# A change to a kernel

A Trainium2 kernel in raw Bass. Each change is traced through the code before it is run; then its result is given, and at the end why.

## The inputs

From the reference program:

~~~python
kernel_name = 'mk_sandwich_d1_jaxref_r8_24f7d8'
_drawn_inputs = setup_inputs
def setup_inputs(seed: int=0):
    np.random.seed(seed)
    _w = jnp.asarray
    def _L0_attn_setup():
        import jax, jax.numpy as jnp
        import numpy as np
        DILATION_RATE = 4
        SEGMENT_SIZE = 64
        key = jax.random.key(seed)
        x = jax.random.normal(key, (4, 1024, 128), dtype=jnp.float32)
        return {'x': x}
    _L0_attn_in = _L0_attn_setup()
    def _L0_ffn_setup():
        import math
        import jax, jax.numpy as jnp
        import numpy as np
        B, T, D, H, E, K, S = (4, 512, 128, 256, 16, 2, 2)
        ROUTE_SCALE = 1.0
        def _swiglu(x, w1, w3, w2):
            return jax.nn.silu(x @ w1) * (x @ w3) @ w2
        key = jax.random.key(seed)
        ks = jax.random.split(key, 9)
        s = 0.02
        return {'x': jax.random.normal(ks[0], (B, T, D), jnp.float32), 'gate_w': jax.random.normal(ks[1], (D, E), jnp.float32) * s, 'gate_b': jnp.zeros((E,), jnp.float32), 'ew1': jax.random.normal(ks[2], (E, D, H), jnp.float32) * s, 'ew3': jax.random.normal(ks[3], (E, D, H), jnp.float32) * s, 'ew2': jax.random.normal(ks[4], (E, H, D), jnp.float32) * s, 'sw1': jax.random.normal(ks[5], (S, D, H), jnp.float32) * s, 'sw3': jax.random.normal(ks[6], (S, D, H), jnp.float32) * s, 'sw2': jax.random.normal(ks[7], (S, H, D), jnp.float32) * s}
    _L0_ffn_in = _L0_ffn_setup()
    _d = {'L0_attn_x': _L0_attn_in['x'], 'L0_ffn_gate_w': _L0_ffn_in['gate_w'], 'L0_ffn_gate_b': _L0_ffn_in['gate_b'], 'L0_ffn_ew1': _L0_ffn_in['ew1'], 'L0_ffn_ew3': _L0_ffn_in['ew3'], 'L0_ffn_ew2': _L0_ffn_in['ew2'], 'L0_ffn_sw1': _L0_ffn_in['sw1'], 'L0_ffn_sw3': _L0_ffn_in['sw3'], 'L0_ffn_sw2': _L0_ffn_in['sw2']}
    _x0 = _d['L0_attn_x']
    _d['L0_attn_x'] = jax.random.normal(jax.random.fold_in(jax.random.key(seed), 1), (4, 512, 128), dtype=_x0.dtype)
    del _x0
    return _d
def setup_inputs(seed=0):
    import zlib
    import numpy as np
    out = dict(_drawn_inputs(seed))
    spreads = {'L0_ffn_gate_b': (0.0, 0.1)}
    factors = {}
    for name, (base, spread) in spreads.items():
        noise = np.random.default_rng([zlib.crc32(name.encode()), seed]).standard_normal(out[name].shape)
        drawn = base * np.exp(spread * noise) if base else spread * noise
        out[name] = jnp.asarray(drawn.astype(out[name].dtype))
    for name, factor in factors.items():
        out[name] = (out[name] * factor).astype(out[name].dtype)
    return out
~~~

## The kernel

This version passes the check below.

~~~python
from contextlib import ExitStack
import concourse.bass as bass
import numpy as np
from concourse import mybir
B, T, D, E, H, S = 4, 512, 128, 16, 256, 2
N = B * T
NT = N // 128
CAP = 320
CH = 8
CW = N // CH
HB = H // 128
SLOT_ROWS = (128, 128, 64)
HW = 132
EPS = 1e-5
UNASSIGNED = -1.0e38
ROUNDS = 8
SU = S * HB
ZEROED = 64
AHEAD = 4
BY_SCALAR = 2
START = 4
C_ID, C_BLOCK, C_BEFORE, C_DELTA = 0, 128, 256, 384
C_IOTA = 512
C_CAND = C_IOTA + 384
C_STEP = C_CAND + 3 * (2 * ROUNDS)
C_FIRST = C_STEP + 2 * ROUNDS
C_EIX = C_FIRST + 3
C_PLACE = C_EIX + E
C_SPREAD = C_PLACE + 1
C_SLOT = C_SPREAD + E
C_GBASE = C_SLOT + 3
C_CBASE = C_GBASE + 1
C_PAD = C_CBASE + 1
C_ALL = C_PAD + HW
def constants():
    c = np.zeros((128, C_ALL), np.float32)
    p = np.arange(128)
    c[:, C_ID:C_ID + 128] = np.eye(128)
    same = p[:, None] // CH == p[None, :] // CH
    c[:, C_BLOCK:C_BLOCK + 128] = same
    c[:, C_BEFORE:C_BEFORE + 128] = same & (p[:, None] < p[None, :])
    c[:, C_DELTA:C_DELTA + 128] = np.eye(128) - np.eye(128, k=1)
    c[:, C_IOTA:C_IOTA + 384] = np.arange(384)
    for k in range(2 * ROUNDS):
        c[:, C_STEP + k] = 4 ** (ROUNDS - 1 - k % ROUNDS) * (65536 if k < ROUNDS else 1)
    for half_ in range(2):
        for k in range(ROUNDS):
            r = half_ * ROUNDS + k
            following = c[0, C_STEP + r + 1] * np.arange(1, 4) if k < ROUNDS - 1 else np.zeros(3)
            c[:, C_CAND + 3 * r:C_CAND + 3 * r + 3] = following - c[0, C_STEP + r]
    c[:, C_FIRST:C_FIRST + 3] = 4 ** (ROUNDS - 1) * np.arange(1, 4)
    c[:, C_EIX:C_EIX + E] = np.arange(E)
    c[:, C_PLACE] = p // CH + 1
    c[:, C_SPREAD:C_SPREAD + E] = p[:, None] == CH * np.arange(E)
    for k in range(3):
        c[:, C_SLOT + k] = p + 128 * k
    c[:, C_GBASE] = CAP * (p // CH)
    c[:, C_CBASE] = CW * (p % CH)
    c[:, C_PAD + D] = -1.0
    return c
def build(nc, x, gate_w, gate_b, ew1, ew3, ew2, sw1, sw3, sw2, consts, out):
    f32, bf16, f16, i32 = mybir.dt.float32, mybir.dt.bfloat16, mybir.dt.float16, mybir.dt.int32
    ALU, ACT, AX = mybir.AluOpType, mybir.ActivationFunctionType, mybir.AxisListType.X
    v, s_, g_ = nc.vector, nc.scalar, nc.gpsimd
    ctx = ExitStack()
    with ctx:
        def sb(name, shape, dt=f32):
            return ctx.enter_context(nc.sbuf_tensor(name, shape, dt))
        def sem(name):
            return ctx.enter_context(nc.semaphore(name))
        htab = nc.dram_tensor("htab", [N + 1, HW], f32).ap()
        ytab = nc.dram_tensor("ytab", [2 * N, D], f32).ap()
        def tiled(ap):
            v = ap.rearrange("(a q rp r2) d -> r2 rp q a d", q=64, rp=2, r2=2)
            return [[v[r2][rp] for rp in range(2)] for r2 in range(2)]
        def tiles(buf):
            v = buf[:, :, :].rearrange("p (a rp) d -> p rp a d", rp=2)
            return [[v[64 * r2:64 * r2 + 64, rp] for rp in range(2)] for r2 in range(2)]
        def move(eng, dst, src, done):
            for r2 in range(2):
                for rp in range(2):
                    eng.dma_start(dst[r2][rp], src[r2][rp]).then_inc(done, 16)
        cst = sb("cst", [128, C_ALL])
        xs_in = sb("x_in", [128, NT, D])
        xn = sb("xn", [128, NT, D + 2])
        xnT = sb("xnT", [128, NT, 128])
        P = sb("P", [128, NT, 128])
        x1 = sb("x1", [128, NT, D])
        h = sb("h", [128, NT, HW])
        hT = sb("hT", [128, NT * 128])
        ones = sb("ones", [128, 2])
        zeros = sb("zeros", [128, 512])
        idle = sb("idle", [128, 512], bf16)
        bn = [sb(f"bn{k}", [128, NT, 6]) for k in range(4)]
        mv = [sb(f"mv{k}", [128, NT, 2]) for k in range(4)]
        var = [sb(f"var{k}", [128, NT]) for k in range(4)]
        rstd = [sb(f"rstd{k}", [128, NT]) for k in range(4)]
        nmean = [sb(f"nmean{k}", [128, NT]) for k in range(4)]
        shift = [sb(f"shift{k}", [128, NT]) for k in range(4)]
        lsum = sb("lsum", [128, NT])
        lsq = sb("lsq", [128, NT])
        half = sb("half", [128, 4])
        lg = sb("lg", [128, NT, E])
        mx = sb("mx", [128, NT])
        ex = sb("ex", [128, NT, E])
        sc = sb("sc", [128, NT, E])
        inv = sb("inv", [128, NT])
        top = sb("top", [128, NT, 8])
        pick = sb("pick", [128, NT, 8], mybir.dt.uint32)
        oh1 = sb("oh1", [128, NT, E])
        oh2 = sb("oh2", [128, NT, E])
        asg = sb("asg", [128, NT, E], bf16)
        bias = sb("bias", [128, E])
        gw = sb("gw", [128, E])
        wmP = sb("wmP", [128, 2, E, CH])
        onesb = sb("onesb", [128, 128], bf16)
        blockb = sb("blockb", [128, 128], bf16)
        beforef = cst[:, C_BEFORE:C_BEFORE + 128]
        deltah = sb("deltah", [128, 128], f16)
        ident = cst[:, C_ID:C_ID + 128]
        act = sb("act", [128, E])
        rank = sb("rank", [128, E])
        used = sb("used", [128, E])
        at_place = sb("at_place", [128, E])
        lval = sb("lval", [128, 1])
        lspread = sb("lspread", [128, E], bf16)
        elist = sb("elist", [128, E])
        e320 = sb("e320", [128, E + AHEAD])
        elist_i = sb("elist_i", [128, E + 1], i32)
        K = sb("K", [128, CW])
        m32 = sb("m32", [128, CW], i32)
        s32 = sb("s32", [128, CW], i32)
        part = sb("part", [128, 2, CW], i32)
        hi = sb("hi", [128, CW])
        lo = sb("lo", [128, CW])
        key2 = sb("key2", [128, CW])
        assigned = sb("assigned", [128, CW])
        junk = sb("junk", [128, 3, CW])
        above = sb("above", [128, CW])
        cand = sb("cand", [128, 3])
        cnt = sb("cnt", [128, 3], bf16)
        step = sb("step", [128, 1])
        moves = sb("moves", [128, 3, 4])
        tot = sb("tot", [128, 2])
        ties = sb("ties", [128, CW])
        aboves = sb("aboves", [128, CW])
        tied = sb("tied", [128, CW])
        rem = sb("rem", [128, 1])
        offs = sb("offs", [128, 2])
        off = sb("off", [128, 1])
        gstart = sb("gstart", [128, 1])
        R = sb("R", [128, CW + 1], f16)
        Dl = sb("Dl", [128, CW + 1], f16)
        w1s = sb("w1s", [128, S, H])
        w3s = sb("w3s", [128, S, H])
        w2s = sb("w2s", [128, S * HB, D])
        w2m = sb("w2m", [128, S * HB, D])
        sil = sb("sil", [128, 2, 512])
        upc = sb("upc", [128, 2, 512])
        gu = sb("gu", [128, 4 * SU, 512])
        ge = sb("ge", [128, 2, 384], f16)
        tokf = sb("tokf", [128, 3 * (E + AHEAD + 1)])
        idx = sb("idx", [128, AHEAD, 3], i32)
        ne1 = sb("ne1", [128, AHEAD, 3])
        dst = sb("dst", [128, AHEAD, 3], i32)
        wdiff = sb("wdiff", [128, AHEAD, 3])
        wslot = sb("wslot", [128, AHEAD, 3])
        xg = sb("xg", [128, AHEAD, 3, HW])
        w1e = sb("w1e", [128, AHEAD, H])
        w3e = sb("w3e", [128, AHEAD, H])
        w2e = sb("w2e", [128, AHEAD, HB, D])
        xgT = sb("xgT", [128, 2, CAP])
        sile = sb("sile", [128, HB, CAP])
        gue = sb("gue", [128, HB, CAP])
        ye = sb("ye", [128, 2, 3, D])
        y = sb("y", [128, 2 * NT, D])
        total = sb("total", [128, NT, D])
        res = xs_in
        bank = [ctx.enter_context(nc.psum_tensor(f"bank{i}", [128, 512], f32)) for i in range(8)]
        P_BANK = ((0, 1, 2), (3, 5, 6))
        G_BANK, U_BANK = (1, 2), (3, 5)
        SG_BANK, SU_BANK = (0, 1), (3, 5)
        GATE_PARTS, GATE_BANK = ((0, 3), (3, 4)), (2, 4)
        SUM_BANK = (4, 0, 7, 1)
        def group(b, last=False):
            return slice(8 * (b % 2) + b // 2, 8 * (b % 2) + 8, 2) if last else slice(4 * b, 4 * b + 4)
        def group_tiles(b, last=False):
            return range(NT)[group(b, last)]
        def attended_pair(t):
            return bank[4 + (t // 2) % 4][:, 0:2 * (D + 2)].rearrange("p (t d) -> p t d", t=2)
        def attended(t):
            return attended_pair(t)[:, t % 2, :]
        def of_slot(ap, j):
            return ap[:, bass.ds(j, 1)]
        def load_x(eng, r2):
            for half_ in range(2):
                a = CH // 2 * half_
                for rp in range(2):
                    eng.dma_start(tiles(xs_in)[r2][rp][:, a:a + CH // 2], tiled(x)[r2][rp][:, a:a + CH // 2]).then_inc(s_x[half_], 16)
        s_id, s_const, s_w, s_bias = sem("identity_loaded"), sem("constants_loaded"), sem("weights_loaded"), sem("bias_loaded")
        s_x = [sem("x_first_half_loaded"), sem("x_second_half_loaded")]
        s_zero, s_pad, s_hw = sem("zeros_set"), sem("pad_row_written"), sem("htab_written")
        s_half, s_set, s_cc = sem("half_set"), sem("fills_set"), sem("constants_cast")
        s_var = [sem(f"var{k}_ready") for k in range(4)]
        s_r = [sem(f"rstd{k}_ready") for k in range(4)]
        s_sh1, s_idle, s_xnv = sem("attn_shift_ready"), sem("idle_set"), sem("xn_by_vector_ready")
        s_hv = sem("last_h_ready")
        s_last = sem("last_tiles_ready")
        s_fin4 = sem("last_result_ready")
        s_xn, s_xt, s_xtc = sem("xn_ready"), sem("x_transposed"), sem("xT_copied")
        s_sc, s_ex, s_pv, s_x1 = sem("scores_ready"), sem("probs_ready"), sem("attn_ready"), sem("x1_ready")
        s_h, s_ht, s_htc, s_lg = sem("h_ready"), sem("h_transposed"), sem("hT_copied"), sem("logits_ready")
        s_lmx, s_gex = sem("logits_centred"), sem("gate_exp_ready")
        s_h1 = sem("choices_in_h")
        s_asg, s_nct = sem("assigned_ready"), sem("expert_counts_ready")
        s_lval, s_spread, s_list = sem("list_values_ready"), sem("list_spread"), sem("list_ready")
        s_wm, s_kt = sem("masked_logits_ready"), sem("expert_major_ready")
        s_cnt, s_tot = sem("counts_ready"), sem("totals_ready")
        s_up, s_sil, s_gu, s_w2m = sem("shared_up_done"), sem("shared_silu_done"), sem("shared_gu_done"), sem("mean_w2_ready")
        s_eq, s_eqt, s_R, s_D, s_Dc = (sem("ties_counted"), sem("tie_totals"), sem("rows_ready"), sem("differences_ready"),
                                       sem("differences_copied"))
        s_ge, s_G, s_tok = sem("slots_compared"), sem("prefix_rows_ready"), sem("tokens_of_slots")
        s_wl = [sem(f"expert_weights{k}_loaded") for k in range(AHEAD)]
        s_gat = [sem(f"rows{k}_gathered") for k in range(AHEAD)]
        s_sct = [sem("rows_scattered_even"), sem("rows_scattered_odd")]
        s_idx, s_dst = sem("index_copied"), sem("destinations_ready")
        s_gt, s_gtc = sem("gathered_transposed"), sem("gathered_T_copied")
        s_eu, s_es, s_eg, s_ed, s_yc = (sem("expert_up_done"), sem("expert_silu_done"), sem("expert_gu_done"),
                                        sem("expert_down_done"), sem("expert_out_copied"))
        s_y1 = sem("expert_first_tile_copied")
        s_yl = [sem("y_of_even_tiles_loaded"), sem("y_of_odd_tiles_loaded")]
        s_y3 = sem("last_choices_added")
        s_sum = sem("result_summed")
        s_n4, s_fin, s_out = sem("result_normed"), sem("result_ready"), sem("out_written")
        s_v, s_dv = sem("vector_step"), sem("vector_end_step")
        counts_from_start = (s_sil, s_gu, s_gt, s_dst, s_yc, s_y1, s_gtc, s_eg, s_ed, s_tok, s_G)
        def places(eng, n, body, start=0):
            def from_(i, k):
                with eng.If(i + k < n):
                    body(i + k, k)
                    if k + 1 < AHEAD:
                        from_(i, k + 1)
            with eng.Fori(start, E - AHEAD + 1 + start, AHEAD) as i:
                from_(i, 0)
        def loaded(j, k):
            return 48 // AHEAD * (j - k) + 48
        def scattered(eng, n):
            eng.wait_ge(s_sct[0], 48 * ((n + 1) // 2) + ZEROED)
            eng.wait_ge(s_sct[1], 48 * (n // 2) + ZEROED)
        def load_results(eng, r2):
            for rp in range(2):
                eng.dma_start(tiles(y)[r2][rp], tiled(ytab[:, :])[r2][rp]).then_inc(s_yl[rp], 16)
        def store(eng, g, r2):
            eng.wait_ge(s_fin, g + 1) if g < B - 1 else eng.wait_ge(s_fin4, 1)
            a = group(g, True).start // 2
            eng.dma_start(tiled(out)[r2][g // 2][:, a:a + 4], tiles(res)[r2][g // 2][:, a:a + 4]).then_inc(s_out, 16)
        def in_use(eng):
            return eng.value_load(elist_i[0:1, E:E + 1], min_val=2, max_val=E)
        block = ctx.enter_context(nc.Block())
        @block.sync
        def _(sp):
            load_x(sp, 0)
            for s in counts_from_start:
                sp.sem_inc(s, START)
            sp.dma_start(cst[:, 128:C_ALL], consts[:, 128:C_ALL]).then_inc(s_const, 16)
            sp.dma_start(gw[:], gate_w).then_inc(s_w, 16)
            sp.dma_start(w1s[:], sw1.rearrange("s d h -> d s h")).then_inc(s_w, 16)
            sp.dma_start(w3s[:], sw3.rearrange("s d h -> d s h")).then_inc(s_w, 16)
            sp.dma_start(w2s[:], sw2.rearrange("s (k p) d -> p (s k) d", p=128)).then_inc(s_w, 16)
            sp.dma_start(bias[:], gate_b.rearrange("(o e) -> o e", o=1).broadcast_to([128, E])).then_inc(s_bias, 16)
            sp.wait_ge(s_const, 16)
            sp.dma_start(htab[N:N + 1, :], cst[0:1, C_PAD:C_PAD + HW]).then_inc(s_pad, 16)
            sp.wait_ge(s_h1, 1)
            move(sp, tiled(htab[0:N, :]), tiles(h), s_hw)
            sp.wait_ge(s_list, 1)
            n = in_use(sp)
            def load_weights(j, k):
                e = sp.value_load(elist_i[0:1, bass.ds(j, 1)], min_val=0, max_val=E - 1)
                sp.wait_ge(s_ed, j + 1 - AHEAD + START)
                sp.dma_start(w1e[:, k], ew1[bass.ds(e, 1)].rearrange("o d h -> d (o h)")).then_inc(s_wl[k], 16)
                sp.dma_start(w3e[:, k], ew3[bass.ds(e, 1)].rearrange("o d h -> d (o h)")).then_inc(s_wl[k], 16)
                sp.dma_start(w2e[:, k], ew2[bass.ds(e, 1)].rearrange("o (k p) d -> p (o k) d", p=128)).then_inc(s_wl[k], 16)
            places(sp, n, load_weights)
            scattered(sp, n)
            load_results(sp, 0)
            for g in range(B - 1):
                store(sp, g, 0), store(sp, g, 1)
            store(sp, B - 1, 0)
            sp.wait_ge(s_out, 128)
        @block.gpsimd
        def _(pool):
            pool.memset(half[:], -0.5).then_inc(s_half, 1)
            pool.memset(zeros[:], 0.0).then_inc(s_zero, 1)
            g_.memset(xn[:, :, D:D + 2], 1.0)
            g_.memset(P[:], 0.0).then_inc(s_set, 1)
            pool.wait_ge(s_half, 1)
            def normalise(k, b, shifted):
                q = group(b, k == 3)
                seen = (3 if k == 3 else 2) * b
                pool.wait_ge(s_var[k], b + 1)
                g_.tensor_tensor(rstd[k][:, q], var[k][:, q], half[:], ALU.pow).then_inc(s_r[k], 1)
                if shifted:
                    pool.wait_ge(s_r[k], seen + 1)
                    g_.tensor_tensor(shift[k][:, q], nmean[k][:, q], rstd[k][:, q], ALU.mult).then_inc(s_r[k], 1)
            for b in range(B):
                normalise(0, b, b < BY_SCALAR)
            for b in range(B + 1):
                if b < B:
                    normalise(1, b, False)
                if b:
                    normalise(2, b - 1, True)
            pool.wait_ge(s_r[1], B)
            g_.tensor_tensor(shift[1][:], mv[1][:, :, 0], rstd[1][:], ALU.mult).then_inc(s_sh1, 1)
            pool.wait_ge(s_const, 16)
            g_.tensor_copy(blockb[:], cst[:, C_BLOCK:C_BLOCK + 128])
            g_.tensor_copy(deltah[:], cst[:, C_DELTA:C_DELTA + 128]).then_inc(s_cc, 1)
            g_.memset(onesb[:], 1.0)
            g_.memset(ones[:], 1.0).then_inc(s_set, 1)
            pool.wait_ge(s_zero, 1)
            for k in range(8):
                pool.dma_start(ytab[N // 4 * k:N // 4 * (k + 1), :].rearrange("(p r) d -> p (r d)", p=128),
                               zeros[:, :]).then_inc(s_sct[k % 2], 16)
            g_.memset(xg[:], 0.0)
            with pool.Fori(0, 4) as c:
                for k in range(SU):
                    pool.wait_ge(s_sil, c * SU + k + 1 + START)
                    g_.tensor_tensor(gu[:, bass.ds(c * SU + k, 1), :].rearrange("p o n -> p (o n)"), sil[:, k % 2], upc[:, k % 2],
                                     ALU.mult).then_inc(s_gu, 1)
            pool.wait_ge(s_sct[1], ZEROED)
            pool.wait_ge(s_pad, 16)
            pool.wait_ge(s_list, 1)
            n = in_use(pool)
            last_token, last_result = pool.to_reg(N), pool.to_reg(2 * N - 1)
            def gather(j, k):
                pool.wait_ge(s_gt, j + 1 - AHEAD + START)
                pool.wait_ge(s_dst, j + 1 - AHEAD + START)
                pool.wait_ge(s_tok, j + 1 + START)
                g_.tensor_copy(idx[:, k], tokf[:, bass.ds(3 * j, 3)]).then_inc(s_idx, 1)
                pool.wait_ge(s_hw, 64)
                pool.wait_ge(s_idx, j + 1)
                for m, rows in enumerate(SLOT_ROWS):
                    g_.indirect_dma_start(
                        out=xg[0:rows, k, m, :], out_offset=None, in_=htab[:, :],
                        in_offset=bass.IndirectOffsetOnAxis(ap=idx[0:rows, k, m:m + 1], axis=0),
                        bounds_check=last_token, oob_is_err=False).then_inc(s_gat[k], 16)
            def scatter(j, k):
                this = pool.compute_val(j + 1 + START)
                pool.wait_ge(s_sct[0], ZEROED)
                pool.wait_ge(s_dst, this)
                pool.wait_ge(s_y1, this)
                for m, rows in enumerate(SLOT_ROWS):
                    if m == 1:
                        pool.wait_ge(s_sct[1], ZEROED)
                        pool.wait_ge(s_yc, this)
                    g_.indirect_dma_start(
                        out=ytab[:, :], out_offset=bass.IndirectOffsetOnAxis(ap=dst[0:rows, k, m:m + 1], axis=0),
                        in_=ye[0:rows, k % 2, m, :], in_offset=None,
                        bounds_check=last_result, oob_is_err=False).then_inc(s_sct[k % 2], 16)
            gather(0, 0), gather(1, 1)
            for k in range(2, AHEAD):
                with pool.If(n > k):
                    gather(k, k)
            with pool.If(n > AHEAD):
                gather(AHEAD, 0)
            def scatter_and_gather(j, k):
                scatter(j, k)
                with pool.If(j + AHEAD + 1 < n):
                    gather(j + AHEAD + 1, (k + 1) % AHEAD)
            places(pool, n, scatter_and_gather)
            for b in range(B):
                normalise(3, b, True)
                q = group(b, True)
                pool.wait_ge(s_r[3], 3 * b + 2)
                g_.tensor_tensor(shift[3][:, q], shift[3][:, q], shift[1][:, q], ALU.subtract).then_inc(s_r[3], 1)
        @block.scalar
        def _(ac):
            load_x(ac, 1)
            ac.dma_start(cst[:, 0:128], consts[:, 0:128]).then_inc(s_id, 16)
            def norm(k, t, dst_, src):
                return s_.activation(dst_, src, ACT.Identity, bias=shift[k][:, t:t + 1], scale=rstd[k][:, t:t + 1])
            def norm_x(b):
                ac.wait_ge(s_r[0], 2 * b + 2)
                for t in range(4 * b, 4 * b + 4):
                    last = norm(0, t, xn[:, t, 0:D], xs_in[:, t, :])
                last.then_inc(s_xn, 1)
            def copy_xT(b):
                ac.wait_ge(s_xt, b + 1)
                s_.activation(xnT[:, 4 * b:4 * b + 4, :], bank[b % 2][:, :], ACT.Identity).then_inc(s_xtc, 1)
            def exponentials(b):
                ac.wait_ge(s_sc, b + 1)
                ac.wait_ge(s_set, 1)
                sc4 = bank[2 + b % 2][:, :].rearrange("p (t k) -> p t k", t=4)
                for r2 in range(2):
                    q = slice(64 * r2, 64 * r2 + 64)
                    s_.activation(P[q, 4 * b:4 * b + 4, q], sc4[q, :, q], ACT.Exp, scale=float(D) ** -0.5).then_inc(s_ex, 1)
            def norm_h(b):
                ac.wait_ge(s_r[2], 2 * b + 2)
                for t in range(4 * b, 4 * b + 4):
                    last = norm(2, t, h[:, t, 0:D], x1[:, t, :])
                last.then_inc(s_h, 1)
            def copy_hT(b):
                ac.wait_ge(s_ht, b + 1)
                s_.activation(hT[:, 512 * b:512 * b + 512], bank[b % 2][:, :], ACT.Identity).then_inc(s_htc, 1)
            norm_x(0), norm_x(1), copy_xT(0), copy_xT(1), exponentials(0), copy_xT(2), exponentials(1)
            copy_xT(3), exponentials(2), exponentials(3)
            def gate_exponentials(part_):
                ac.wait_ge(s_lmx, part_ + 1)
                q = slice(4 * GATE_PARTS[part_][0], 4 * GATE_PARTS[part_][1])
                s_.activation(ex[:, q, :], sc[:, q, :], ACT.Exp).then_inc(s_gex, 1)
            norm_h(0), copy_hT(0), norm_h(1), copy_hT(1)
            ac.wait_ge(s_w, 64)
            s_.activation(w2m[:], w2s[:], ACT.Identity, scale=1.0 / S).then_inc(s_w2m, 1)
            norm_h(2), copy_hT(2)
            gate_exponentials(0), copy_hT(B - 1)
            gate_exponentials(1)
            s_.preload_act_table(ACT.Silu)
            with ac.Fori(0, 4) as c:
                for k in range(SU):
                    ac.wait_ge(s_up, c * SU + k + 1)
                    ac.wait_ge(s_gu, c * SU + k - 1 + START)
                    s_.activation(sil[:, k % 2], bank[SG_BANK[k % 2]][:], ACT.Silu)
                    s_.activation(upc[:, k % 2], bank[SU_BANK[k % 2]][:], ACT.Identity).then_inc(s_sil, 1)
            n = in_use(ac)
            def copy_gathered(j, k):
                ac.wait_ge(s_gt, j + 1 + START)
                s_.activation(xgT[:, k % 2], bank[0][:, 0:CAP], ACT.Identity).then_inc(s_gtc, 1)
            def hidden(j, k):
                for hb in range(HB):
                    ac.wait_ge(s_eu, 2 * j + hb + 1)
                    s_.activation(sile[:, hb], bank[G_BANK[hb]][:, 0:CAP], ACT.Silu).then_inc(s_es, 1)
            def weigh(j, k):
                ac.wait_ge(s_ed, j + 1 + START)
                ac.wait_ge(s_sct[k % 2], 24 * (j - k % 2) + ZEROED)
                ac.wait_ge(s_dst, j + 1 + START)
                for m, rows in enumerate(SLOT_ROWS):
                    last = s_.activation(ye[0:rows, k % 2, m], bank[6][0:rows, 128 * m:128 * m + 128], ACT.Identity,
                                         scale=wslot[0:rows, k, m:m + 1])
                    if m == 0:
                        last.then_inc(s_y1, 1)
                last.then_inc(s_yc, 1)
            copy_gathered(0, 0)
            def expert(j, k):
                hidden(j, k)
                with ac.If(j + 1 < n):
                    copy_gathered(j + 1, (k + 1) % AHEAD)
                weigh(j, k)
            places(ac, n, expert)
            scattered(ac, n)
            load_results(ac, 1)
            for b in range(B - 1):
                ac.wait_ge(s_r[3], 3 * b + 3)
                for i, t in enumerate(group_tiles(b, True)):
                    last = norm(3, t, total[:, t, :], bank[SUM_BANK[b]][:, 128 * i:128 * i + 128])
                last.then_inc(s_n4, 1)
            ac.wait_ge(s_r[3], 3 * B)
            for i, t in enumerate(group_tiles(B - 1, True)):
                ac.wait_ge(s_last, i + 1)
                last = s_.activation(res[:, t, :], total[:, t, :], ACT.Identity, bias=shift[3][:, t:t + 1])
            last.then_inc(s_fin4, 1)
            store(ac, B - 1, 1)
        @block.vector
        def _(dv):
            done = [0]
            def link(ins):
                done[0] += 1
                ins.then_inc(s_v, 1)
                dv.wait_ge(s_v, done[0])
            ended = [0]
            def end_link(ins):
                ended[0] += 1
                ins.then_inc(s_dv, 1)
                dv.wait_ge(s_dv, ended[0])
            def stats(k, b, src):
                for i, t in enumerate(group_tiles(b, k == 3)):
                    last = v.bn_stats(bn[k][:, t, :], src(i, t))
                wait = end_link if k == 3 else link
                wait(last)
                for t in group_tiles(b, k == 3):
                    last = v.bn_aggr(mv[k][:, t, :], bn[k][:, t, :])
                wait(last)
                q = group(b, k == 3)
                if k != 1:
                    v.tensor_scalar(nmean[k][:, q], mv[k][:, q, 0], -1.0, None, ALU.mult)
                    v.tensor_scalar(var[k][:, q], mv[k][:, q, 1], EPS, None, ALU.add).then_inc(s_var[k], 1)
            def be(ap):
                return ap.rearrange("p (o e) -> p o e", o=1).broadcast_to([128, NT, E])
            v.memset(idle[:], 0.0).then_inc(s_idle, 1)
            for b in range(B):
                dv.wait_ge(s_x[b // 2], 64)
                stats(0, b, lambda i, t: xs_in[:, t, :])
            for b in range(BY_SCALAR, B):
                dv.wait_ge(s_r[0], BY_SCALAR + b + 1)
                for t in group_tiles(b):
                    last = v.tensor_scalar(xn[:, t, 0:D], xs_in[:, t, :], mv[0][:, t, 0:1], rstd[0][:, t:t + 1],
                                           ALU.subtract, ALU.mult)
                last.then_inc(s_xnv, 1)
            for b in range(B + 1):
                if b < B:
                    q = group(b)
                    dv.wait_ge(s_pv, b + 1)
                    for t in (4 * b, 4 * b + 2):
                        v.tensor_copy(lsum[:, t:t + 2], attended_pair(t)[:, :, D])
                    stats(1, b, lambda i, t: attended(t)[:, 0:D])
                    link(v.scalar_tensor_tensor(lsq[:, q], lsum[:, q], EPS * 16, lsum[:, q], ALU.mult, ALU.mult))
                    v.tensor_tensor(var[1][:, q], lsq[:, q], mv[1][:, q, 1], ALU.add).then_inc(s_var[1], 1)
                if b:
                    dv.wait_ge(s_r[1], b)
                    for t in group_tiles(b - 1):
                        last = v.scalar_tensor_tensor(x1[:, t, :], attended(t)[:, 0:D], rstd[1][:, t:t + 1], xs_in[:, t, :],
                                                      ALU.mult, ALU.add)
                    last.then_inc(s_x1, 1)
                    dv.wait_ge(s_x1, b)
                    stats(2, b - 1, lambda i, t: x1[:, t, :])
            dv.wait_ge(s_r[2], 2 * B - 1)
            for t in group_tiles(B - 1):
                last = v.tensor_scalar(h[:, t, 0:D], x1[:, t, :], mv[2][:, t, 0:1], rstd[2][:, t:t + 1],
                                       ALU.subtract, ALU.mult)
            last.then_inc(s_hv, 1)
            dv.wait_ge(s_bias, 16)
            for part_, (b0, b1) in enumerate(GATE_PARTS):
                q = slice(4 * b0, 4 * b1)
                nt = 4 * (b1 - b0)
                logits = bank[GATE_BANK[part_]][:, 0:E * nt].rearrange("p (t e) -> p t e", e=E)
                def bc(ap):
                    return ap[:, q].rearrange("p (t o) -> p t o", o=1).broadcast_to([128, nt, E])
                dv.wait_ge(s_lg, b1)
                link(v.tensor_reduce(mx[:, q], logits, AX, ALU.max))
                v.tensor_tensor(sc[:, q, :], logits, bc(mx), ALU.subtract).then_inc(s_lmx, 1)
                v.tensor_copy(lg[:, q, :], logits)
                dv.wait_ge(s_gex, part_ + 1)
                link(v.tensor_reduce(mx[:, q], ex[:, q, :], AX, ALU.add))
                link(v.reciprocal(inv[:, q], mx[:, q]))
                link(v.tensor_tensor(sc[:, q, :], ex[:, q, :], bc(inv), ALU.mult))
                link(v.tensor_tensor(sc[:, q, :], sc[:, q, :],
                                     bias[:].rearrange("p (o e) -> p o e", o=1).broadcast_to([128, nt, E]), ALU.add))
                for t in range(NT)[q]:
                    last = v.max(top[:, t, :], sc[:, t, :])
                link(last)
                for t in range(NT)[q]:
                    last = v.max_index(pick[:, t, :], top[:, t, :], sc[:, t, :])
                link(last)
            dv.wait_ge(s_const, 16)
            eix = be(cst[:, C_EIX:C_EIX + E])
            v.tensor_tensor(oh1[:], eix, pick[:, :, 0:1].broadcast_to([128, NT, E]), ALU.is_equal)
            link(v.tensor_tensor(oh2[:], eix, pick[:, :, 1:2].broadcast_to([128, NT, E]), ALU.is_equal))
            link(v.scalar_tensor_tensor(asg[:], oh1[:], -0.5, oh2[:], ALU.add, ALU.add))
            for rp in range(2):
                last = v.scalar_tensor_tensor(wmP[:, rp, :, :].rearrange("p e c -> p c e"), asg[:, rp::2, :], -2 * UNASSIGNED,
                                              lg[:, rp::2, :], ALU.mult, ALU.min)
            last.then_inc(s_wm, 1)
            v.tensor_tensor(oh1[:], oh1[:], lg[:], ALU.mult)
            link(v.tensor_tensor(oh2[:], oh2[:], lg[:], ALU.mult))
            v.tensor_reduce(h[:, :, D + 1], oh1[:], AX, ALU.add)
            v.tensor_reduce(h[:, :, D + 2], oh2[:], AX, ALU.add)
            v.memset(h[:, :, D + 3], 0.0)
            v.tensor_copy(h[:, :, D], pick[:, :, 0]).then_inc(s_h1, 1)
            dv.wait_ge(s_kt, 1)
            by_token = "p (q rp r2) -> p rp r2 q"
            kt = bank[7][:, 0:CW]
            v.tensor_scalar(K[:, :].rearrange(by_token, rp=2, r2=2), kt.rearrange("p (rp r2 q) -> p rp r2 q", rp=2, r2=2),
                            0.0, None, ALU.add)
            link(v.tensor_scalar(cand[:], cst[:, C_FIRST:C_FIRST + 3], 65536.0, -2147483648.0, ALU.mult, ALU.add))
            link(v.tensor_scalar(m32[:], K[:, :].bitcast(i32), 31, 2147483647, ALU.arith_shift_right, ALU.bitwise_and))
            link(v.tensor_tensor(s32[:], K[:, :].bitcast(i32), m32[:], ALU.bitwise_xor))
            link(v.tensor_scalar(part[:, 0], s32[:], -65536, None, ALU.bitwise_and))
            v.tensor_scalar(part[:, 1], s32[:], 65535, None, ALU.bitwise_and)
            link(v.tensor_copy(hi[:], part[:, 0]))
            start = done[0]
            per_round, between = 3, 6
            def search(half_, key, i, k):
                nth = half_ * ROUNDS + i * 4 + k
                steps = start + nth * per_round + half_ * between
                for m in range(3):
                    last = v.tensor_scalar(junk[:, m], key[:], cand[:, m:m + 1], None, ALU.is_ge, ALU.add,
                                           accum_out=cnt[:, m:m + 1])
                last.then_inc(s_cnt, 1)
                v.tensor_scalar(moves[:, :, 3], cst[:, bass.ds(C_CAND + 3 * nth, 3)], cand[:, 0:1], None,
                                ALU.add)
                v.tensor_copy(step[:], cst[:, bass.ds(C_STEP + nth, 1)]).then_inc(s_v, 1)
                dv.wait_ge(s_v, steps + 1)
                dv.wait_ge(s_tot, nth + 1)
                v.tensor_scalar(moves[:, :, 0:3], bank[6][:, 0:3].rearrange("p (o m) -> p o m", o=1).broadcast_to([128, 3, 3]),
                                float(CAP), step[:, 0:1], ALU.is_ge, ALU.mult).then_inc(s_v, 1)
                dv.wait_ge(s_v, steps + 2)
                v.tensor_reduce(cand[:], moves[:], AX, ALU.add).then_inc(s_v, 1)
                dv.wait_ge(s_v, steps + 3)
            with dv.Fori(0, 2) as i:
                for k in range(4):
                    search(0, hi, i, k)
            done[0] += ROUNDS * per_round
            link(v.tensor_scalar(act[:], bank[6][:, 256:256 + E], 0.5 - N / 2, None, ALU.is_gt))
            v.tensor_tensor(used[:], act[:], cst[:, C_EIX:C_EIX + E], ALU.mult)
            link(v.tensor_tensor_scan(rank[:], ones[:, 0:1].broadcast_to([128, E]), act[:], 0.0, ALU.mult, ALU.add))
            link(v.scalar_tensor_tensor(at_place[:], rank[:], cst[:, C_PLACE:C_PLACE + 1], used[:], ALU.is_equal, ALU.mult,
                                        accum_out=lval[:, 0:1]))
            v.tensor_scalar(lspread[:], cst[:, C_SPREAD:C_SPREAD + E], lval[:, 0:1], None, ALU.mult).then_inc(s_lval, 1)
            link(v.tensor_copy(lo[:], part[:, 1]))
            link(v.scalar_tensor_tensor(key2[:], hi[:], cand[:, 0:1], lo[:], ALU.subtract, ALU.add))
            link(v.tensor_copy(cand[:], cst[:, C_FIRST:C_FIRST + 3]))
            v.tensor_scalar(assigned[:], K[:], UNASSIGNED / 2, None, ALU.is_gt)
            v.tensor_copy(R[:, CW:CW + 1], cst[:, C_CBASE:C_CBASE + 1])
            v.tensor_copy(elist_i[:, E:E + 1], rank[:, E - 1:E])
            dv.wait_ge(s_spread, 1)
            v.tensor_scalar(e320[:, 0:E], bank[6][:, 272:272 + E], float(CAP), None, ALU.mult)
            v.tensor_copy(elist[:], bank[6][:, 272:272 + E])
            v.tensor_copy(elist_i[:, 0:E], bank[6][:, 272:272 + E]).then_inc(s_list, 1)
            assert done[0] == start + ROUNDS * per_round + between, done[0] - start - ROUNDS * per_round
            with dv.Fori(0, 2) as i:
                for k in range(4):
                    search(1, key2, i, k)
            done[0] += ROUNDS * per_round
            v.tensor_scalar(above[:], key2[:], cand[:, 0:1], None, ALU.is_gt, ALU.add, accum_out=tot[:, 0:1])
            v.scalar_tensor_tensor(ties[:], key2[:], cand[:, 0:1], assigned[:], ALU.is_equal, ALU.mult,
                                   accum_out=tot[:, 1:2]).then_inc(s_eq, 1)
            dv.wait_ge(s_eq, 1)
            one = ones[:, 0:1].broadcast_to([128, CW])
            v.tensor_tensor_scan(aboves[:], one, above[:], 0.0, ALU.mult, ALU.add)
            link(v.tensor_tensor_scan(tied[:], one, ties[:], 0.0, ALU.mult, ALU.add))
            dv.wait_ge(s_eqt, 1)
            v.tensor_scalar(rem[:], bank[6][:, 0:1], -1.0, float(CAP), ALU.mult, ALU.add)
            link(v.tensor_copy(offs[:], bank[6][:, 2:4]))
            v.tensor_scalar(off[:], offs[:, 1:2], rem[:, 0:1], offs[:, 0:1], ALU.min, ALU.add)
            link(v.tensor_scalar(tied[:], tied[:], offs[:, 1:2], rem[:, 0:1], ALU.add, ALU.min))
            v.scalar_tensor_tensor(R[:, 0:CW], aboves[:], offs[:, 0:1], tied[:], ALU.add, ALU.add).then_inc(s_R, 1)
            link(v.tensor_tensor(gstart[:], off[:], cst[:, C_GBASE:C_GBASE + 1], ALU.add))
            dv.wait_ge(s_list, 1)
            def compare(j, k):
                dv.wait_ge(s_G, j - 1 + START)
                v.tensor_scalar(ge[:, k], cst[:, C_IOTA:C_IOTA + 384], of_slot(e320, j), gstart[:, 0:1],
                                ALU.add, ALU.is_ge).then_inc(s_ge, 1)
            def tokens(j, k):
                dv.wait_ge(s_G, j + 1 + START)
                dv.wait_ge(s_tok, j + START)
                for m in range(3):
                    prefix = bank[P_BANK[k][m]]
                    last = v.tensor_scalar(junk[:, m], prefix[:, 0:CW], cst[:, C_SLOT + m:C_SLOT + m + 1],
                                           prefix[:, CW:CW + 1], ALU.is_le, ALU.add,
                                           accum_out=tokf[:, bass.ds(3 * j + m, 1)])
                last.then_inc(s_tok, 1)
            compare(0, 0)
            dv.wait_ge(s_D, 1)
            v.tensor_copy(Dl[:], bank[5][:, 0:CW + 1]).then_inc(s_Dc, 1)
            compare(1, 1)
            n = in_use(dv)
            def tokens_and_compare(j, k):
                tokens(j, k % 2)
                with dv.If(j + 2 < n):
                    compare(j + 2, k % 2)
            tokens_and_compare(0, 0), tokens_and_compare(1, 1)
            places(dv, n, tokens_and_compare, 2)
            steps = done[0]
            def expert(j, k):
                dv.wait_ge(s_gat[k], loaded(j, k))
                v.tensor_scalar(ne1[:, k], xg[:, k, :, D], of_slot(elist, j), None, ALU.not_equal)
                v.tensor_tensor(wdiff[:, k], xg[:, k, :, D + 2], xg[:, k, :, D + 1], ALU.subtract).then_inc(s_v, 3)
                dv.wait_ge(s_v, steps + 6 * j + 3)
                v.tensor_tensor(wdiff[:, k], wdiff[:, k], ne1[:, k], ALU.mult).then_inc(s_v, 3)
                dv.wait_ge(s_v, steps + 6 * j + 6)
                dv.wait_ge(s_yc, j + 1 - AHEAD + START)
                v.tensor_tensor(wslot[:, k], wdiff[:, k], xg[:, k, :, D + 1], ALU.add)
                dv.wait_ge(s_sct[k % 2], 24 * (j - k % 2) + 48 - 24 * AHEAD + ZEROED)
                dv.wait_ge(s_tok, n + START)
                v.scalar_tensor_tensor(dst[:, k], ne1[:, k], float(N), tokf[:, bass.ds(3 * j, 3)],
                                       ALU.mult, ALU.add).then_inc(s_dst, 1)
                for hb in range(HB):
                    dv.wait_ge(s_es, 2 * j + hb + 1)
                    v.tensor_tensor(gue[:, hb], sile[:, hb], bank[U_BANK[hb]][:, 0:CAP], ALU.mult).then_inc(s_eg, 1)
            places(dv, n, expert)
            def end_stats(b):
                dv.wait_ge(s_sum, b + 1)
                stats(3, b, lambda i, t: bank[SUM_BANK[b]][:, 128 * i:128 * i + 128])
            def residual(b):
                q = group(b, True)
                dv.wait_ge(s_n4, b + 1)
                v.tensor_tensor(res[:, q, :], total[:, q, :], x1[:, q, :], ALU.add).then_inc(s_fin, 1)
            end_stats(0), end_stats(1)
            q = group(B - 1, True)
            dv.wait_ge(s_yl[1], 32)
            v.tensor_tensor(y[:, q, :], y[:, q, :], y[:, NT + q.start:NT + q.stop:2, :], ALU.add).then_inc(s_y3, 1)
            end_stats(2), end_stats(3), residual(0), residual(1)
            dv.wait_ge(s_r[3], 3 * B - 2)
            for i, t in enumerate(group_tiles(B - 1, True)):
                v.scalar_tensor_tensor(total[:, t, :], bank[SUM_BANK[B - 1]][:, 128 * i:128 * i + 128],
                                       rstd[3][:, t:t + 1], x1[:, t, :], ALU.mult, ALU.add).then_inc(s_last, 1)
            residual(2)
        @block.tensor
        def _(pe):
            t_ = nc.tensor
            def keep_clock(bank_, times):
                for _i in range(times):
                    t_.matmul(bank[bank_][:], idle[:, 0:128], idle[:], start=True, stop=True)
            def transpose_x(b):
                pe.wait_ge(s_xn, b + 1) if b < BY_SCALAR else pe.wait_ge(s_xnv, b + 1 - BY_SCALAR)
                if b == 0:
                    pe.wait_ge(s_id, 16)
                else:
                    pe.wait_ge(s_xtc, max(b - 1, 1)) if b >= 2 else None
                for t in range(4):
                    last = t_.transpose(bank[b % 2][:, 128 * t:128 * t + 128], xn[:, 4 * b + t, 0:D], ident)
                last.then_inc(s_xt, 1)
            def scores(b):
                pe.wait_ge(s_xtc, b + 1)
                if b >= 2:
                    pe.wait_ge(s_ex, 2 * (b - 1))
                for t in range(4):
                    xt = xnT[:, 4 * b + t, :]
                    last = t_.matmul(bank[2 + b % 2][:, 128 * t:128 * t + 128], xt, xt, start=True, stop=True)
                last.then_inc(s_sc, 1)
            def attend(b):
                pe.wait_ge(s_ex, 2 * (b + 1))
                if b >= 2:
                    pe.wait_ge(s_x1, b - 1)
                for t in range(4 * b, 4 * b + 4):
                    last = t_.matmul(attended(t), P[:, t, :], xn[:, t, :], start=True, stop=True)
                last.then_inc(s_pv, 1)
            def transpose_h(b):
                pe.wait_ge(s_h, b + 1) if b < B - 1 else pe.wait_ge(s_hv, 1)
                pe.wait_ge(s_htc, b - 1) if b >= 2 else pe.wait_ge(s_xtc, b + 3)
                for t in range(4):
                    last = t_.transpose(bank[b % 2][:, 128 * t:128 * t + 128], h[:, 4 * b + t, 0:D], ident)
                last.then_inc(s_ht, 1)
            def gate(b):
                pe.wait_ge(s_htc, b + 1)
                part_ = b // 3
                for t in range(4 * b, 4 * b + 4):
                    at = E * (t - 4 * GATE_PARTS[part_][0])
                    last = t_.matmul(bank[GATE_BANK[part_]][:, at:at + E], hT[:, 128 * t:128 * t + 128], gw[:],
                                     start=True, stop=True)
                last.then_inc(s_lg, 1)
            pe.wait_ge(s_idle, 1)
            with pe.Fori(0, 7):
                keep_clock(7, 4)
            transpose_x(0), transpose_x(1), scores(0), transpose_x(2), attend(0), scores(1)
            transpose_x(3), scores(2), attend(1), scores(3)
            keep_clock(0, 8)
            attend(2)
            keep_clock(0, 12)
            attend(3)
            keep_clock(3, 4)
            pe.wait_ge(s_w, 64)
            for b in range(B):
                transpose_h(b)
                keep_clock(3, 4 if b < 2 else 2)
                gate(b)
                if b < 2:
                    keep_clock(3, 6)
            def up(c, k):
                sh, hb = k // HB, k % HB
                xt = hT[:, bass.ds(c * 512, 512)]
                pe.wait_ge(s_sil, c * SU + k - 1 + START)
                t_.matmul(bank[SG_BANK[k % 2]][:], w1s[:, sh, 128 * hb:128 * hb + 128], xt, start=True, stop=True)
                t_.matmul(bank[SU_BANK[k % 2]][:], w3s[:, sh, 128 * hb:128 * hb + 128], xt,
                          start=True, stop=True).then_inc(s_up, 1)
            def totals(nth):
                pe.wait_ge(s_cnt, nth + 1)
                t_.matmul(bank[6][:, 0:3], blockb[:], cnt[:], start=True, stop=True).then_inc(s_tot, 1)
            def down(g, i):
                t = group_tiles(g, True)[i]
                for k in range(SU):
                    t_.matmul(bank[SUM_BANK[g]][:, 128 * i:128 * i + 128],
                              gu[:, SU * (t // 4) + k, 128 * (t % 4):128 * (t % 4) + 128],
                              w2m[:, k, :], start=i == 0 and k == 0, stop=False)
            up(0, 0), up(0, 1)
            pe.wait_ge(s_wm, 1)
            for rp in range(2):
                last = t_.transpose(bank[7][:, 128 * rp:128 * rp + 128],
                                    wmP[:, rp, :, :].rearrange("p e c -> p (e c)"), ident)
            last.then_inc(s_kt, 1)
            pe.wait_ge(s_set, 2)
            for t in range(NT):
                last = t_.matmul(bank[6][:, 256:256 + E], onesb[:], asg[:, t, :], start=t == 0, stop=t == NT - 1)
            last.then_inc(s_nct, 1)
            up(0, 2), up(0, 3)
            def rounds(i):
                for k in range(SU):
                    totals(4 * i + k)
                    up(i + 1, k)
            with pe.Fori(0, 2) as i:
                rounds(i)
            pe.wait_ge(s_lval, 1)
            t_.matmul(bank[6][:, 272:272 + E], onesb[:], lspread[:], start=True, stop=True).then_inc(s_spread, 1)
            rounds(2)
            pe.wait_ge(s_gu, 2 * SU + START)
            pe.wait_ge(s_w2m, 1)
            pe.wait_ge(s_sil, 4 * SU + START)
            for t in range(4):
                totals(12 + t)
                down(0, t)
                keep_clock(0, 2)
            block_ = cst[:, C_BLOCK:C_BLOCK + 128]
            pe.wait_ge(s_eq, 1)
            t_.matmul(bank[6][:, 0:2], block_, tot[:], start=True, stop=True)
            t_.matmul(bank[6][:, 2:4], beforef, tot[:], start=True, stop=True).then_inc(s_eqt, 1)
            down(2, 0), down(2, 1)
            n = in_use(pe)
            pe.wait_ge(s_R, 1)
            t_.matmul(bank[5][:, 0:CW + 1], deltah[:], R[:], start=True, stop=True).then_inc(s_D, 1)
            keep_clock(0, 2)
            pe.wait_ge(s_Dc, 1)
            def prefixes(j, k):
                pe.wait_ge(s_ge, j + 1)
                pe.wait_ge(s_tok, j - 1 + START)
                for m in range(3):
                    last = t_.matmul(bank[P_BANK[k % 2][m]][:, 0:CW + 1], ge[:, k % 2, 128 * m:128 * m + 128], Dl[:],
                                     start=True, stop=True)
                last.then_inc(s_G, 1)
            def clock_and_prefixes(j, k):
                pe.wait_ge(s_tok, j - 1 + START)
                keep_clock(P_BANK[k % 2][0], 4)
                prefixes(j, k)
            prefixes(0, 0), down(2, 2)
            prefixes(1, 1), down(2, 3)
            places(pe, n, clock_and_prefixes, 2)
            def transpose_gathered(j, k):
                pe.wait_ge(s_gat[k], loaded(j, k))
                pe.wait_ge(s_gtc, j + START)
                for m, rows in enumerate(SLOT_ROWS):
                    last = t_.transpose(bank[0][:, 128 * m:128 * m + rows], xg[0:rows, k, m, 0:D],
                                        ident[0:rows, 0:rows])
                last.then_inc(s_gt, 1)
            def expert_up(j, k):
                pe.wait_ge(s_wl[k], loaded(j, k))
                pe.wait_ge(s_gtc, j + 1 + START)
                pe.wait_ge(s_eg, 2 * j + START)
                for hb in range(HB):
                    t_.matmul(bank[G_BANK[hb]][:, 0:CAP], w1e[:, k, 128 * hb:128 * hb + 128], xgT[:, k % 2], start=True, stop=True)
                    t_.matmul(bank[U_BANK[hb]][:, 0:CAP], w3e[:, k, 128 * hb:128 * hb + 128], xgT[:, k % 2],
                              start=True, stop=True).then_inc(s_eu, 1)
            def expert_down(j, k):
                pe.wait_ge(s_yc, j + START)
                for hb in range(HB):
                    pe.wait_ge(s_eg, 2 * j + hb + 1 + START)
                    for m in (0, 2, 1):
                        rows = SLOT_ROWS[m]
                        last = t_.matmul(bank[6][0:rows, 128 * m:128 * m + 128], gue[:, hb, 128 * m:128 * m + rows],
                                         w2e[:, k, hb, :], start=m == 0 and hb == 0, stop=m == 1 and hb == HB - 1)
                last.then_inc(s_ed, 1)
            pe.wait_ge(s_tok, n + START)
            transpose_gathered(0, 0)
            def expert(j, k):
                expert_up(j, k)
                with pe.If(j + 1 < n):
                    transpose_gathered(j + 1, (k + 1) % AHEAD)
                expert_down(j, k)
            places(pe, n, expert)
            pe.wait_ge(s_gu, 4 * SU + START)
            pe.wait_ge(s_eg, 2 * n + START)
            for g in (1, 3):
                for i in range(4):
                    down(g, i)
            keep_clock(2, 12)
            for g in range(B):
                choices = 2 if g < B - 1 else 1
                if g < B - 1:
                    pe.wait_ge(s_yl[g // 2], 32)
                else:
                    pe.wait_ge(s_y3, 1)
                for i, t in enumerate(group_tiles(g, True)):
                    for c in range(choices):
                        last = t_.matmul(bank[SUM_BANK[g]][:, 128 * i:128 * i + 128], ident, y[:, c * NT + t, :],
                                         start=False, stop=i == 3 and c == choices - 1)
                last.then_inc(s_sum, 1)
_INS = ["L0_attn_x", "L0_ffn_gate_w", "L0_ffn_gate_b", "L0_ffn_ew1", "L0_ffn_ew3", "L0_ffn_ew2",
        "L0_ffn_sw1", "L0_ffn_sw3", "L0_ffn_sw2"]
def kernel(**inputs):
    import numpy as _np
    import concourse.bacc as _bacc
    from concourse import mybir as _mybir
    from concourse.bass_utils import run_bass_kernel_spmd as _run
    nc = _bacc.Bacc("TRN2", target_bir_lowering=False, num_devices=1)
    arrays, args = {}, []
    for name in _INS:
        a = _np.ascontiguousarray(inputs[name])
        if name == "L0_attn_x":
            a = a.reshape(N, D)
        arrays[f"in_{name}"] = a
        args.append(nc.dram_tensor(f"in_{name}", a.shape, _mybir.dt.from_np(a.dtype), kind="ExternalInput").ap())
    arrays["in_constants"] = constants()
    args.append(nc.dram_tensor("in_constants", (128, C_ALL), _mybir.dt.float32, kind="ExternalInput").ap())
    args.append(nc.dram_tensor("out_0", (N, D), _mybir.dt.float32, kind="ExternalOutput").ap())
    build(nc, *args)
    r = _run(nc, [arrays], core_ids=[0])
    return r.results[0]["out_0"].reshape(B, T, D)
~~~

## The check

Each version is built for the chip and then run in the instruction-level simulator with its race detector on. The run must end, and the outputs must be finite and agree with the reference within bounds. A version can fail by a data race, a semaphore race, a deadlock, NaN or inf, wrong values, a read of memory that it has not written, or a refusal by the build. The simulator fills memory that was never written with NaN and refuses most reads of bytes that still belong to an earlier tile.

## Change 1, to the kernel above

~~~diff
--- before.py
+++ after.py
@@ -835,8 +835,10 @@
                         last = t_.matmul(bank[6][0:rows, 128 * m:128 * m + 128], gue[:, hb, 128 * m:128 * m + rows],
                                          w2e[:, k, hb, :], start=m == 0 and hb == 0, stop=m == 1 and hb == HB - 1)
                 last.then_inc(s_ed, 1)
+            keep_clock(6, 2)
             pe.wait_ge(s_tok, n + START)
             transpose_gathered(0, 0)
+            keep_clock(6, 4)
             def expert(j, k):
                 expert_up(j, k)
                 with pe.If(j + 1 < n):
~~~

### Trace

1. The diff, in order.
 - Hunk line 1 adds `keep_clock(6, 2)` on TensorE between the definition of `expert_down` and `pe.wait_ge(s_tok, n + START)`. It writes bank 6, all 128 partitions and 512 columns, twice.
 - Hunk line 2 adds `keep_clock(6, 4)` after `transpose_gathered(0, 0)`. It writes the same bank four times.
 - No semaphore, shape or index changes.

2. Operand check. `keep_clock` issues `t_.matmul(bank[bank_][:], idle[:, 0:128], idle[:], start=True, stop=True)`. The output is 512 fp32 columns, exactly one 2 KiB bank. `idle` is bf16, set by VectorE before `s_idle`, which TensorE waited on at its start, and nothing rewrites it. The build has nothing new to refuse.

3. Users of bank 6 before this point.
 - Attention results sit there through `attended_pair`, read before `s_x1`.
 - `totals` writes columns 0:3, and the counts at 256 and the list at 272 are read before `s_list`.
 - `rem` and `offs` read columns 0:4 before `s_R`, and TensorE passed `pe.wait_ge(s_R, 1)`. All of these readers are finished.
 - `P_BANK = ((0, 1, 2), (3, 5, 6))` makes bank 6 the third prefix bank of every odd place.

4. First trips of the prefix stage. `prefixes(0, 0)` writes banks 0, 1, 2. `prefixes(1, 1)` writes 3, 5, 6 and raises `s_G` to 2+START = 6. VectorE's `tokens(1, 1)` waits for `s_G` at 6, reads `bank[P_BANK[k][m]]`, so banks 3, 5, 6, and raises `s_tok` to 6.

5. A middle trip, j=7. `places(pe, n, clock_and_prefixes, 2)` starts at j=2 with k=0, so k and j share parity and j=7 has k=1. Before its writes TensorE waits for `s_tok` at j-1+START = 10, which means `tokens(5)` is complete. The earlier reader of banks 3, 5, 6 is covered there.

6. Last trip, taking n=16, the value when all sixteen experts have assignments. At j=15, k=1, TensorE waits for `s_tok` at 18, which covers tokens 0 to 13. It then writes banks 3, 5, 6 and raises `s_G` to 20. VectorE needs exactly that increment for `tokens(15)`, via `dv.wait_ge(s_G, j + 1 + START)`, then reads bank 6 at m=2.

7. Is anything between the j=15 prefix and `keep_clock(6, 2)` waiting for that read? The next TensorE wait is `pe.wait_ge(s_tok, n + START)`, value 20, and it stands after the added call. The added call itself waits for nothing. So TensorE may start zeroing bank 6 as soon as its j=15 prefix matmuls are issued, while VectorE has just been released to compare banks 3, 5 and then 6. The write and the read of `prefix[:, 0:CW]` and `prefix[:, CW:CW + 1]` have no order between them.

8. Does this depend on n? For odd n, say 15, the last prefix j=14 uses banks 0, 1, 2, and its wait at 13+START covers tokens 0 to 12. `tokens(13)`, a reader of bank 6, is still uncovered when `keep_clock(6, 2)` issues. For n=2, `tokens(1)` is uncovered likewise. Every permitted n leaves one bank 6 reader open.

9. Consequence. The Trainium skill's PSUM page says a TensorE write and a VectorE read on one bank and quadrant at once is a collision, unarbitrated by the hardware. If the zeros land first, bank 6's third slot tile also gets a wrong token count, but that is downstream of the unordered pair.

10. The second call, `keep_clock(6, 4)`. It follows the wait at `n + START`, so all token reads are complete. ScalarE reads bank 6 only in `weigh`, after `s_ed`, which `expert_down(0)` raises later on TensorE. `copy_gathered(0, 0)` touches bank 0 only. Nothing is unordered here.

11. Do the leftover written-bits disturb `expert_down`? Its first matmul, m=0 and hb=0, has `start` true on 128 partitions, which clears the bits of the whole bank; the m=2 and m=1 tiles then overwrite on hb=0 and add on hb=1. That is sound. No wait count moves, so there is no new deadlock or semaphore ambiguity.

12. Weighing. The missing order of step 7 exists for every n and every schedule, and a race detector meets it at bank 6 before any output can be compared. Wrong token values would be secondary. The forecast is a data race between the `keep_clock(6, 2)` writes and the last odd place's `tokens` read of bank 6.

Verdict before the run: it fails with a data race (chance of passing: 3 in 100).

### Result

The version failed with a data race.

~~~text
PsumBankConflict: PSUM bank conflict (core 0): PE WRITE(bank6) and the earlier DVE READ(bank6) both use PSUM bank 6, partitions 0-31, and nothing orders them: the earlier instruction is DVE instruction #375 and engine PE is only synchronized with DVE instructions through #372.
Prior Instruction I-1649 : DVE TensorScalarPtr out=[dt.float32@junk_set+512:[[768, 128], [1, 256]], dt.float32@tokf_set:R[DVE_tmp_1647][[63, 128], [1, 1]]] in=[dt.float32@bank6_set:[[512, 128], [1, 256]], dt.float32@cst_set+998:[[1133, 128], [1, 1]], dt.float32@bank6_set+256:[[512, 128], [1, 1]]] op0=AluOpType.is_le reverse0=False op1=AluOpType.add reverse1=False apply_transpose=False is_tensor_scalar_addr=False is_scalar_tensor_tensor=False is_tensor_tensor_scan=False negate_second_output=False  update:S[tokens_of_slots]++1
Current Instruction I-2440 :  PE Matmult out=[dt.float32@bank6_set:[[512, 128], [1, 512]]] in=[dt.bfloat16@idle_set:[[512, 128], [1, 512]], dt.bfloat16@idle_set:[[512, 128], [1, 128]]] start_tensor_calc=True stop_tensor_calc=True tile_size=(128, 128) tile_position=(0, 0) 
~~~

## Trying a fix

Step 7 found it: the PE WRITE is the first of the added `keep_clock(6, 2)`, and DVE #375 is the m=2 `tokens` read of bank 6. This repair puts `pe.wait_ge(s_tok, n + START)` ahead of that write. Banks 4 and 7 hold partial sums, so no bank is free before the wait.

~~~diff
--- before.py
+++ after.py
@@ -836,6 +836,6 @@
                                          w2e[:, k, hb, :], start=m == 0 and hb == 0, stop=m == 1 and hb == HB - 1)
                 last.then_inc(s_ed, 1)
+            pe.wait_ge(s_tok, n + START)
             keep_clock(6, 2)
-            pe.wait_ge(s_tok, n + START)
             transpose_gathered(0, 0)
             keep_clock(6, 4)
~~~

The wait at `n + START` is met only when `tokens(n - 1)` has ended, so every VectorE read of bank 6 precedes both added calls. ScalarE reads the bank next in `weigh`, after `s_ed`, and `expert_down(0)` overwrites it with `start` on its first matmul. No count moves and the wait already existed, so no deadlock is added. A hidden second fault is the small remaining risk, since the run stopped at the first one. Chance of passing: 96 in 100.

The patched version passed the check.

The run confirms that the existing wait at `n + START`, placed ahead of both added calls, orders the bank 6 reads before them; the patched version was not run on a chip. The patch cures the fault and keeps all six added matmuls in bank 6. It gives up only the place of the first two before the wait: they now issue after it. Dropping those two instead would leave no added write there.

## Why change 1 failed

The Trainium skill's PSUM page gives the rule: a TensorE write and a VectorE read on one bank and quadrant at once raise an error, and the read can return wrong data. Before the change, TensorE's first write to bank 6 after the prefixes was in `expert_down`, behind `pe.wait_ge(s_tok, n + START)`. A run of the failing version on a chip could go wrong whenever the accesses overlap (not run).

The trace in hindsight. Step 7 decided it, and step 8 supplied the odd case, "`tokens(13)`, a reader of bank 6, is still uncovered". The message's gap from #372 to #375 matches that case better than the n=16 walk of step 6: with an odd n, `compare(n - 1)` is followed at once by the three reads of `tokens(n - 2)`, while with an even n the bank 6 read lies six instructions on. So n was likely odd here. Recounted: at j=14 the wait is 17, START plus 13 tokens, so 0 to 12; at j=15 it is 18, so 0 to 13. Steps 7, 8 and 10 hold. The patched version keeps both calls in bank 6 after the wait, which agrees with step 10; neither call was run alone.

To carry over. When filler matmuls are added to a reused PSUM bank, find the last read or write of that bank by each other engine and check that a wait covering it stands before the filler, for odd and even trip counts where banks alternate.
